# A change to a kernel

A Trainium2 kernel in raw Bass. Each change is traced through the code before it is run; then its result is given, and at the end why.

## The inputs

From the reference program:

~~~python
kernel_name = 'mk_perceiver_d2_seqx_r4_e1a62c'
~~~

The reference program's inputs, by name, type and shape:

~~~text
x: float32 [32, 32, 512]
ctx_512: float32 [32, 257, 128]
L0_xattn_Wq: float32 [2048, 512]
L0_xattn_w_kc_q: float32 [16, 128, 384]
L0_xattn_w_kc_kv: float32 [16, 128, 128]
L0_xattn_W_qr: float32 [16, 384, 64]
L0_xattn_W_kr: float32 [16, 128, 64]
L0_xattn_Wo: float32 [512, 2048]
L0_attn_Wq: float32 [512, 512]
L0_attn_bq: float32 [512]
L0_attn_Wk: float32 [512, 64]
L0_attn_bk: float32 [64]
L0_attn_Wv: float32 [512, 64]
L0_attn_bv: float32 [64]
L0_attn_Wo: float32 [512, 512]
L0_attn_bo: float32 [512]
L0_ffn_SU_ug: float32 [512]
L0_ffn_SU_dp: float32 [2048]
L0_ffn_Wscale_ug: float32 [4096]
L0_ffn_Wscale_dp: float32 [512]
L0_ffn_W_up: float32 [2048, 512]
L0_ffn_W_gate: float32 [2048, 512]
L0_ffn_W_down: float32 [512, 2048]
L1_xattn_Wq: float32 [2048, 512]
L1_xattn_w_kc_q: float32 [16, 128, 384]
L1_xattn_w_kc_kv: float32 [16, 128, 128]
L1_xattn_W_qr: float32 [16, 384, 64]
L1_xattn_W_kr: float32 [16, 128, 64]
L1_xattn_Wo: float32 [512, 2048]
L1_attn_w_qkv: float32 [512, 1536]
L1_attn_w_out: float32 [512, 512]
L1_attn_q_gamma: float32 [32]
L1_attn_k_gamma: float32 [32]
L1_ffn_gate_weight: float32 [32, 512]
L1_ffn_gate_up_proj: float32 [32, 384, 512]
L1_ffn_down_proj: float32 [32, 512, 192]
L1_ffn_layer_alpha: float32 []
~~~

## The kernel

This version passes the check below. Parts that the changes do not touch are left out, as marked.

~~~python
from contextlib import ExitStack
import numpy as np
import concourse.bass as bass
from concourse import mybir
ALU = mybir.AluOpType
ACT = mybir.ActivationFunctionType
F32 = mybir.dt.float32
F32R = mybir.dt.float32r
U32 = mybir.dt.uint32
AX_X = mybir.AxisListType.X
P = 128
BANK = 512
B, S, D = 32, 32, 512
TOK = B * S
NT = TOK // P
BPT = P // S
KD = D // P
L, DC = 257, 128
LC = (L - 1) // P
XH, XK, DCQ, RR = 16, 128, 384, 64
QC = DCQ // P
AH, DH = 16, 32
# ... lines 23 to 25 left out
INTER = 2048
FC = INTER // P
# ... lines 28 to 43 left out
    def __init__(self, sem, base=0):
        self.sem, self.base = sem, base
class Program:
    def __init__(self, eng):
        self.e, self.passed = eng, {}
    def wait_ge(self, signal, n):
        value = signal.base + n
        if n > 0 and self.passed.get(id(signal.sem), 0) < value:
            self.e.wait_ge(signal.sem, value)
            self.passed[id(signal.sem)] = value
class Signals:
    def __init__(self, nc, ctx):
        self.nc, self.ctx, self.sems, self.total = nc, ctx, {}, {}
    def take(self, name, total):
        if name not in self.sems:
            self.sems[name] = self.ctx.enter_context(self.nc.semaphore(f"s_{name}"))
        base = self.total.get(name, 0)
        self.total[name] = base + total
        return Signal(self.sems[name], base)
# ... lines 63 to 65 left out
    return tuple(v[index] for v in pair)
def accumulate(pe, out, pairs, first=True, last=True):
# ... lines 68 to 70 left out
class Shared:
    def __init__(self, nc, ctx, d):
        self.nc, self.d = nc, d
        def keep(name, shape, dt=F32):
            return ctx.enter_context(nc.sbuf_tensor(name, shape, dt))
        banks = ctx.enter_context(nc.psum_tensor("banks", [P, 8, BANK], F32))
        self.psum = lambda first, n=1: banks[:, first:first + n, :].rearrange("p a n -> p (a n)")
        self.x = keep("x", [P, NT, D])
        self.xn = [keep(f"xn{i}", [P, D]) for i in range(3)]
# ... lines 80 to 86 left out
        take = self.signals.take
# ... lines 88 to 93 left out
        self.normed = take("normed", 0)
        self.turned = take("turned", 0)
# ... lines 96 to 115 left out
    def add_rows(self, free):
        self.xn_free.append(free)
        return len(self.xn_free) - 1
    def rows_free(self, eng, use):
        if use >= 3:
            for signal, n in self.xn_free[use - 3]:
                eng.wait_ge(signal, n)
    def normalise(self, dve, g, use):
        i = g % NT
        dve.wait_ge(self.rstd_set, g + 1)
        self.rows_free(dve, use)
        dve.e.tensor_scalar(self.xn[use % 3][:], self.x[:, i, :], self.moments[:, i, 0:1], self.rstd[:, i:i + 1],
                            ALU.subtract, ALU.mult).then_inc(self.normed.sem, 1)
    def turn(self, pe, g, use, bank):
        pe.wait_ge(self.ident_landed, 16)
        pe.wait_ge(self.normed, g + 1)
        buf = self.xn[use % 3]
        for k in range(KD):
            ins = pe.e.transpose(bank[:, k * P:(k + 1) * P], buf[:, k * P:(k + 1) * P], self.ident[:])
        ins.then_inc(self.turned.sem, 1)
class Weights:
    def __init__(self, sh, k, ap, src, n):
        self.sh, self.k, self.ap, self.src, self.n = sh, k, ap, src, n
    def load(self, sp):
        if self.k >= NSLOT:
            for signal, n in self.sh.w_free[self.k - NSLOT]:
                sp.wait_ge(signal, n)
        sp.e.dma_start(self.ap[:, 0:self.n], self.src[:, 0:self.n]).then_inc(self.sh.w_landed[self.k % NSLOT].sem, 16)
    def landed(self, eng):
        eng.wait_ge(self.sh.w_landed[self.k % NSLOT], 16 * (self.k // NSLOT + 1))
class Stage:
    def __init__(self, sh, number, left):
        self.sh, self.g0, self.left = sh, NT * number, left
        take = sh.signals.take
        self.rows = [sh.add_rows([(sh.turned, self.g0 + i + 1)]) for i in range(NT)]
        self.take = take
    def begin(self, eng):
        for signal, n in self.left:
            eng.wait_ge(signal, n)
# ... lines 155 to 158 left out
    def normalise(self, dve, i):
        self.sh.normalise(dve, self.g0 + i, self.rows[i])
    def turn(self, pe, i, bank):
        self.sh.turn(pe, self.g0 + i, self.rows[i], bank)
    def turned(self, eng, i):
        eng.wait_ge(self.sh.turned, self.g0 + i + 1)
# ... lines 165 to 169 left out
    def __init__(self, sh, name, number, left, arena):
        super().__init__(sh, number, left)
        self.name, self.arena = name, arena
        self.after = None
        self.qT = self.sb("qT", [P, NT, XH, P])
    def sb(self, n, shape, dt=F32, arena=None):
        return (arena or self.arena).enter_context(self.sh.nc.sbuf_tensor(f"{self.name}_{n}", shape, dt))
    def queries_done(self, eng):
        for signal, n in self.queries:
            eng.wait_ge(signal, n)
    def attention_memory(self):
        sb, take, sh = self.sb, self.take, self.sh
# ... lines 182 to 188 left out
        self.pT = [tuple(sb(f"pT_{v}{i}", [P, LC, BANK], F32R) for v in ("hi", "lo")) for i in range(2)]
        self.kvs = [tuple(sb(f"kvs_{v}{i}", [P, LC, DC], F32R) for v in ("hi", "lo")) for i in range(2)]
# ... lines 191 to 220 left out
        cols = self.qT[:, b // BPT, :, :].rearrange("p h n -> p (h n)")
# ... lines 222 to 236 left out
        raw, landed, ctx = self.craw[b % 2], self.c_landed[b % 2], self.sh.d["ctx"]
# ... lines 238 to 262 left out
        raw, dst, rot, hw = self.craw[b % 2], self.kv[b % 5], self.rot, DC // 2
# ... lines 264 to 382 left out
        dst, (neg, sums, tail) = self.prob[b % 3], (self.small[b % 4][:, n, :] for n in (1, 2, 3))
# ... lines 384 to 427 left out
        dst, (sums, tail, rec) = self.prob[b % 3], (self.small[b % 4][:, n, :] for n in (2, 3, 4))
# ... lines 429 to 435 left out
class FoldedQueries(LatentAttention):
    def __init__(self, sh, name, number, left, arena):
        super().__init__(sh, name, number, left, arena)
        self.cols, self.width = columns(L0_PACK)
        with ExitStack() as part:
            sb, take = (lambda n, shape, dt=F32: self.sb(n, shape, dt, part)), self.take
            self.hT = tuple(sb(f"hT_{v}", [P, KD, TOK], F32R) for v in ("hi", "lo"))
            self.t1 = [sb(f"t1_{i}", [RR, XK]) for i in range(2)]
            self.t2 = [sb(f"t2_{i}", [P, DC]) for i in range(2)]
            self.mq = [tuple(sb(f"mq_{v}{i}", [P, KD * DC], F32R) for v in ("hi", "lo")) for i in range(2)]
        self.h_hi, self.h_lo = take("h_hi", NT), take("h_lo", NT)
# ... lines 447 to 461 left out
        use = self.small_use[n, h]
# ... lines 463 to 467 left out
    def w(self, h, key, rows=P):
# ... lines 469 to 513 left out
    def ask(self, pe, h):
        pe.wait_ge(self.mq_hi, h + 1)
        pe.wait_ge(self.mq_lo, h + 1)
        pe.wait_ge(self.h_hi, NT)
        pe.wait_ge(self.h_lo, NT)
        for t in range(TOK // BANK):
            pe.wait_ge((self.q0_set, self.q1_set)[t], h - 1)
            accumulate(pe, self.sh.psum((2 * h + t) % 4), [p for k in range(KD) for p in parts(
                cut(self.mq[h % 2], slice(None), slice(k * DC, (k + 1) * DC)), self.tokens(k, t))]).then_inc(self.asked.sem, 1)
# ... lines 523 to 543 left out
    def vector(self, dve):
# ... lines 545 to 550 left out
        for h in range(XH + 3):
# ... lines 552 to 567 left out
            if 0 <= f < XH:
                hi, lo = self.mq[f % 2]
                dve.wait_ge(self.mq_hi, f + 1)
                dve.e.tensor_tensor(lo[:], self.sh.psum(4 + self.small_use[3, f] % 2), hi[:], ALU.subtract).then_inc(self.mq_lo.sem, 1)
# ... lines 572 to 575 left out
    def gpsimd(self, pool):
        for i in range(NT):
            self.root(pool, i)
# ... lines 579 to 597 stand in the diff
        self.ws_hi, self.wq_lo, self.kcq_lo = take("ws_hi", XH), take("wq_lo", XH), take("kcq_lo", XH)
# ... lines 599 to 614 left out
    def w(self, h, key, rows=P):
        a, b = self.cols[key]
        return self.head_w[h].ap[0:rows, a:b]
    def tokens(self, k, t):
        return cut(self.hT, slice(None), k, slice(t * BANK, (t + 1) * BANK))
    def sync(self, sp):
# ... lines 621 to 635 stand in the diff
                self.widen(pe, k)
                if k % 2:
                    self.fold_u(pe, k // 2)
                if k + 2 < n:
                    self.ask(pe, k + 2)
            if k >= 1:
                self.narrow(pe, k - 1)
# ... lines 643 to 651 stand in the diff
        pe.wait_ge(self.wq_lo, h + 1)
        accumulate(pe, self.sh.psum(self.ASK), [p for c in range(KD) for p in parts(
            cut(self.ws[h % 2], slice(None), slice(c * XK, (c + 1) * XK)), self.tokens(c, t))]).then_inc(self.asked.sem, 1)
    def fold_u(self, pe, h):
        bank = self.sh.psum(self.SMALL)
        self.head_w[h].landed(pe)
        if h == 0:
            pe.wait_ge(self.h_hi, NT)
            pe.wait_ge(self.h_lo, NT)
# ... lines 661 to 681 left out
    def narrow(self, pe, k):
# ... lines 683 to 685 left out
        for c in range(QC):
            pe.wait_ge((self.pair_set, self.pair_set, self.rest_set)[c], k + 1)
            ins = pe.e.matmul(self.sh.psum(self.SMALL), self.u[h % 2][:, c, :], self.y[k % 3][:, c, :], start=c == 0,
# ... lines 689 to 695 stand in the diff
        self.split_weights_hi(act, 1)
# ... lines 697 to 704 stand in the diff
            act.wait_ge(self.rest_wide, k + 1)
            self.sh.rows_free(act, self.swap[k])
            buf, hw = self.sh.xn[self.swap[k] % 3], P // 2
            act.e.copy(buf[0:hw, :], self.wide(k, 2)[hw:P, :]).then_inc(self.swapped.sem, 1)
            act.e.copy(buf[hw:P, :], self.wide(k, 2)[0:hw, :]).then_inc(self.swapped.sem, 1)
# ... lines 710 to 724 left out
    def keep_u(self, act, h):
        act.wait_ge(self.u_made, h + 1)
        act.wait_ge(self.narrowed, 2 * (h - 1))
        act.e.copy(self.u[h % 2][:].rearrange("p c n -> p (c n)"),
                   self.sh.psum(self.SMALL)[:, 0:QC * P]).then_inc(self.u_set.sem, 1)
    def split_weights_hi(self, act, h):
        self.head_w[h].landed(act)
        act.wait_ge(self.rest_wide, 2 * (h - 1))
        act.e.copy(self.ws[h % 2][0][:], self.head_w[h].ap[:, 0:KD * XK + DCQ]).then_inc(self.ws_hi.sem, 1)
    def query_hi(self, act, k):
        act.wait_ge(self.asked, k + 1)
# ... lines 736 to 755 stand in the diff
            if k + 2 < n:
                self.query_lo(dve, k + 2)
# ... lines 758 to 763 stand in the diff
        return ap.rearrange("p (c i n) -> p c i n", c=n, n=P)
    def rotate(self, dve, k):
        dve.wait_ge(self.tabs, 32)
        dve.wait_ge(self.pair_wide, k + 1)
        dve.wait_ge(self.pair_set, k - 1)
        for c in range(2):
            dve.e.tensor_tensor(self.by_tile(self.turn_part[k % 2][:, 1 - c, :], 1), self.by_tile(self.wide(k, c), 1),
                                self.table(self.sinq[:, c:c + 1], 1), ALU.mult).then_inc(self.sin_set.sem, 1)
        dve.wait_ge(self.narrowed, k - 2)
        for c, m in ((0, 2), (2, 1)):
# ... lines 774 to 777 left out
            dve.e.tensor_tensor(self.by_tile(out, m), self.by_tile(self.wide(k, c, m), m),
                                self.table(self.cosq[:, c:c + m], m), ALU.mult).then_inc(self.cos_set.sem, 1)
    def query_lo(self, dve, k):
        hi, lo = self.qh[k % 2]
        dve.wait_ge(self.qh_hi, k + 1)
        dve.e.tensor_tensor(lo[:], self.sh.psum(self.ASK), hi[:], ALU.subtract).then_inc(self.qh_lo.sem, 1)
    def kcq_low(self, dve, h):
        at = slice(KD * XK, KD * XK + DCQ)
        dve.wait_ge(self.ws_hi, h + 1)
        dve.e.tensor_tensor(self.ws[h % 2][1][:, at], self.head_w[h].ap[:, at], self.ws[h % 2][0][:, at],
# ... lines 788 to 795 stand in the diff
            pool.wait_ge(self.swapped, 2 * k + 2)
            pool.e.tensor_tensor(self.by_tile(buf[:], 1), self.by_tile(buf[:], 1), self.table(self.sinq[:, 2:3], 1),
                                 ALU.mult).then_inc(self.rest_sin.sem, 1)
            pool.wait_ge(self.sin_set, 2 * k + 2)
            pool.wait_ge(self.cos_set, 2 * k + 1)
            pool.e.tensor_tensor(y[:, 0:2], y[:, 0:2], self.turn_part[k % 2][:],
                                 ALU.add).then_inc(self.pair_set.sem, 1)
            pool.wait_ge(self.rest_sin, k + 1)
            pool.wait_ge(self.cos_set, 2 * k + 2)
            pool.e.tensor_tensor(y[:, 2], y[:, 2], buf[:], ALU.add).then_inc(self.rest_set.sem, 1)
# ... lines 806 to 808 left out
    def wq_low(self, pool, h):
        at = slice(0, KD * XK)
        pool.wait_ge(self.ws_hi, h + 1)
        pool.e.tensor_tensor(self.ws[h % 2][1][:, at], self.head_w[h].ap[:, at], self.ws[h % 2][0][:, at],
                             ALU.subtract).then_inc(self.wq_lo.sem, 1)
class SelfAttention(Stage):
    def __init__(self, sh, name, number, left, arena, groups, normed, left_early):
        super().__init__(sh, number, left)
        self.name, self.groups, self.normed, self.left_early = name, groups, normed, left_early
        self.tpg, self.kw, self.vw = AT // groups, groups * P, groups * P if normed else groups * DH
        kw, vw, take = self.kw, self.vw, self.take
        def sb(n, shape, dt=F32):
            return arena.enter_context(sh.nc.sbuf_tensor(f"{name}_{n}", shape, dt))
        def row_buffers(n):
            return [tuple(sb(f"hT_{v}{i}", [P, KD, P], F32R) for v in ("hi", "lo")) for i in n]
# ... lines 824 to 832 left out
        self.hT = row_buffers(range(2))
        self.w_q, self.w_k, self.w_v = (tuple(sb(f"{key}_{v}", [P, KD, n], F32R) for v in ("hi", "lo"))
                                        for key, n in (("wq", D), ("wk", kw), ("wv", vw)))
# ... lines 836 to 850 left out
        self.h_hi, self.h_lo = take("h_hi", NT), take("h_lo", NT)
        self.tabs = take("attn_tabs", 16 * self.n_tabs)
# ... lines 853 to 856 left out
        self.qkv_made = take("qkv_made", 3 * NT)
# ... lines 858 to 875 left out
        self.projected, self.x_added = take("attn_projected", NT), take("attn_x", NT)
# ... lines 877 to 884 stand in the diff
            ("wv", vw, [(self.w_hi, 3), (self.w_lo, 2)]), ("wo", D, [(self.projected, NT)]))]
        self.w_o = self.w[3].ap[:, 0:KD * D].rearrange("p (k n) -> p k n", k=KD)
        self.bank7 = []
        self.bank7.append(("turn", 0))
        for i in range(NT + 5):
            if i + 1 < NT:
                self.bank7.append(("turn", i + 1))
# ... lines 892 to 908 left out
    def bank7_free(self, pe, what, i):
        use = self.bank7.index((what, i))
# ... lines 911 to 919 left out
    def turn_free(self, pe, what, i):
        use = self.turn_use[what, i]
# ... lines 922 to 932 left out
    def mix_free(self, pe, what, i):
        use = self.mix_use[what, i]
# ... lines 935 to 947 left out
    def begin_early(self, eng):
        for signal, n in self.left_early:
            eng.wait_ge(signal, n)
    def turn_early(self, pe, i):
        self.begin_early(pe)
        self.turn_input(pe, i)
    def halves_hi(self, act):
        self.begin_early(act)
        for n, (w, dst, width) in enumerate(zip(self.w, (self.w_q, self.w_k, self.w_v), (D, self.kw, self.vw))):
# ... lines 957 to 964 left out
        for n, (w, dst, width) in enumerate(((self.w[0], self.w_q, D), (self.w[2], self.w_v, self.vw))):
# ... lines 966 to 969 left out
    def halves_pool(self, pool):
        self.begin_early(pool)
        for tile in (*self.kbd, *self.vbd[0:2]):
            pool.e.memset(tile[:], 0.0).then_inc(self.cleared.sem, 1)
        pool.wait_ge(self.w_hi, 2)
        pool.e.tensor_tensor(self.w_k[1][:], self.w[1].ap[:, 0:KD * self.kw].rearrange("p (k n) -> p k n", k=KD),
                             self.w_k[0][:], ALU.subtract).then_inc(self.wk_lo.sem, 1)
# ... lines 977 to 1037 left out
        for which, what, n, turned in ((0, "q", AT, self.q_turned), (1, "k", self.groups, self.k_turned)):
# ... lines 1039 to 1133 left out
        rows = slice(j * DH, (j + 1) * DH)
# ... lines 1135 to 1178 left out
        hi, lo = self.hT[i % 3]
# ... lines 1180 to 1195 left out
    def norm_sums(self, dve, i):
# ... lines 1197 to 1200 left out
        sums = self.tiny[:, i, 0:2, :]
# ... lines 1202 to 1236 left out
    def mask_scores(self, dve, i):
        dst, mx = self.pr[i % 2], self.tiny[:, i, 4, :]
# ... lines 1239 to 1254 left out
    def gpsimd(self, pool):
        self.begin(pool)
        pool.e.memset(self.vbd[2][:], 0.0).then_inc(self.cleared.sem, 1)
        for i in range(NT + 5):
            if i < NT and self.normed:
                half = self.sh.power[:].rearrange("p (o h) -> p o h", o=1).to_broadcast([P, 2, AH])
# ... lines 1261 to 1278 left out
            if i < NT and self.normed:
                hd = DH // 2
                for w in range(2):
# ... lines 1282 to 1284 left out
                    if i:
                        pool.wait_ge(self.qk_set, 2 * (i - 1) + w + 1)
                    for lo, hi in ((0, hd), (hd, 0)):
# ... lines 1288 to 1296 stand in the diff
        self.down = sb("down", [P, FC, D])
        self.z = sb("z", [P, FC, TOK])
        self.other = self.z[:, FC // 2:FC, :].rearrange("p a n -> p (a n)").rearrange("p (a n) -> p a n", a=FC)
        self.had = sb("had", [P, 2, P])
        self.su_ug, self.su_dp = sb("su_ug", [P, KD]), sb("su_dp", [P, FC])
        self.ws_up, self.ws_gate = sb("ws_up", [P, FC]), sb("ws_gate", [P, FC])
        self.ws_down, self.su = sb("ws_down", [P, D]), sb("su", [P, FC])
# ... lines 1304 to 1320 stand in the diff
        self.ug_made = take("ug_made", 4 * FC)
# ... lines 1322 to 1386 stand in the diff
            unit = self.unit(n)
            for t in range(2):
                self.hx_ready(pe, t)
                accumulate(pe, unit[:, t * BANK:(t + 1) * BANK], [p for k in range(KD) for p in parts(
                    cut(self.ug[n % 3], slice(None), slice(k * P, (k + 1) * P)),
                    cut(self.hT, slice(None), k, slice(t * BANK, (t + 1) * BANK)))]).then_inc(self.ug_made.sem, 1)
# ... lines 1393 to 1419 stand in the diff
            act.wait_ge(self.z_set, a - 1)
            act.e.activation(self.sg[a % 2][:], self.unit(2 * a), ACT.Silu,
# ... lines 1422 to 1427 stand in the diff
    def split_up_hi(self, act, n):
        self.wug[n // 4].landed(act)
# ... lines 1430 to 1457 stand in the diff
            dve.wait_ge(self.ug_made, 4 * a + 4)
# ... lines 1459 to 1487 stand in the diff
                to, one, two, op = self.butterfly_ops(src, dst, stride)[n % 16]
                eng.e.tensor_tensor(to, one, two, op).then_inc(signal.sem, 1)
# ... lines 1490 to 1498 stand in the diff
            self.split_up_lo(pool, 2 * a + 1)
# ... lines 1500 to 1505 stand in the diff
        hi, lo = self.ug[n % 3]
        pool.wait_ge(self.ug_hi, n + 1)
        pool.e.tensor_tensor(lo[:], self.ug_source(n), hi[:], ALU.subtract).then_inc(self.ug_lo.sem, 1)
class Experts(Stage):
    BLOCKS = (TOK * TOPK - NE) // P + NE
# ... lines 1511 to 1516 left out
    def __init__(self, sh, name, number, left, arena, out, left_early):
        super().__init__(sh, number, left)
        self.name, self.out, self.left_early = name, out, left_early
        take, n = self.take, self.BLOCKS
        def sb(n, shape, dt=F32):
            return arena.enter_context(sh.nc.sbuf_tensor(f"{name}_{n}", shape, dt))
        self.rows_of = sh.nc.dram_tensor("moe_rows", (TOK + P, self.WIDE), F32, kind="Internal").ap()
        self.sums = [sh.nc.dram_tensor(f"moe_sums{t}", (TOK + P, D), F32, kind="Internal").ap() for t in range(2)]
        self.h = sb("h", [P, NT, D])
        self.hT = [sb(f"hT{i}", [P, D]) for i in range(2)]
# ... lines 1527 to 1532 left out
        self.steps, self.before = sb("steps", [P, TOPK]), sb("before", [P, P])
        self.number, self.slots = sb("number", [P, 1]), sb("slots", [P, 1])
# ... lines 1535 to 1540 left out
        self.one = sb("one", [P, 8, NT])
        self.held, self.full = sb("held", [P, 1]), sb("full", [P, TOPK])
        self.blocks, self.first, self.last = sb("blocks", [P, 1]), sb("first", [P, 1]), sb("last", [P, 1])
# ... lines 1544 to 1557 left out
        self.sg, self.z = ([sb(f"{key}{i}", [P, EI]) for i in range(2)] for key in ("sg", "z"))
        self.zT = [sb(f"zT{i}", [P, 2, P]) for i in range(2)]
        self.y = [sb(f"y{i}", [P, D]) for i in range(self.NY)]
        self.tabs, self.tri_set = take("moe_tabs", 16 * 10), take("tri_set", 1)
        self.x_kept = take("x_kept", 16 * (NT + 2))
        self.h_kept, self.shares_kept = take("h_kept", 16 * (NT + 1)), take("shares_kept", 48)
# ... lines 1564 to 1599 left out
        for dst, key in ((self.gate[:].rearrange("p k n -> p (k n)"), "gate"), (self.tri[:], "tri"), (self.iota[:], "iota"),
                         (self.places[:], "places"), (self.count_to[:], "count_to"), (self.steps[:], "steps"),
                         (self.before[:], "before"), (self.number[:], "number"), (self.slots[:], "slots")):
# ... lines 1603 to 1642 left out
    def load(self, sp, e):
        sp.e.dma_start(self.w[:, e, :], self.sh.d["experts"][e, :, :]).then_inc(self.w_in[e].sem, 16)
    def begin_early(self, eng):
        for signal, n in self.left_early:
            eng.wait_ge(signal, n)
    EARLY = {8: (0, 1), 9: (2, 3), 10: (4,), 11: (5,), 12: (6,)}
    GROUPS = ((0, 4), (4, NT))
    def rows_early(self, dve, i):
        for t in self.EARLY.get(i, ()):
            self.begin_early(dve)
            self.norm_rows(dve, t)
        if i == 10:
            dve.wait_ge(self.tabs, 16 * 10)
            dve.e.tensor_scalar(self.member[:, :, NE:P], self.tri[:, 0:NT * (P - NE)].rearrange("p (i n) -> p i n", i=NT), 0.0,
                                None, ALU.mult).then_inc(self.early_clear.sem, 1)
            dve.e.tensor_scalar(self.same[:, :, 0:1].rearrange("p i o -> p (i o)"), self.places[:, 0:NT], 0.0, None,
                                ALU.mult).then_inc(self.early_clear.sem, 1)
            dve.e.tensor_scalar(self.lane[:], self.places[:, 0:1], -0.5, None, ALU.add).then_inc(self.lane_set.sem, 1)
        if i == 11:
            self.choose(dve, 0)
        if i == 12:
            self.weigh(dve, 0)
    def turn_early(self, pe, i):
        for t in self.EARLY.get(i - 1, ()):
            self.turn_tile(pe, t)
    def ask_early(self, pe, i):
        for t in self.EARLY.get(i - 1, ()):
            self.ask(pe, t)
    def keep_early(self, act, i):
        if i == 11:
            self.exponents(act, 0)
        for t in self.EARLY.get(i - 1, ()):
            self.keep_tile(act, t)
        if i == 11:
            act.wait_ge(self.tabs, 16 * 10)
            act.e.copy(self.tri_r[:], self.tri[:]).then_inc(self.tri_set.sem, 1)
# ... lines 1679 to 1713 left out
    def ask(self, pe, i):
        pe.wait_ge(self.tabs, 16 * 10)
        pe.wait_ge(self.hT_set, i + 1)
        out = self.sh.psum(2)[:, i * NE:(i + 1) * NE]
        accumulate(pe, out, [(self.hT[i % 2][:, k * P:(k + 1) * P], self.gate[:, k, :]) for k in range(KD)]).then_inc(self.logits.sem, 1)
# ... lines 1719 to 1743 left out
        for half in range(2):
# ... lines 1745 to 1747 left out
    def turn_rows(self, pe, j):
        self.rows_landed(pe, j)
        if j == 0:
            pe.wait_ge(self.planned, 2)
        pe.wait_ge(self.xT_set, j)
        for k in range(KD):
            ins = pe.e.transpose(self.x_bank()[:, k * P:(k + 1) * P], self.xg[j % self.NX][:, k * P:(k + 1) * P], self.sh.ident[:])
        ins.then_inc(self.x_turned.sem, 1)
# ... lines 1756 to 1777 left out
        sh = self.sh
# ... lines 1779 to 1824 left out
    def keep_rows(self, act, j):
        act.wait_ge(self.x_turned, j + 1)
        act.wait_ge(self.hidden_made, j - 1)
        act.e.copy(self.xT[j % 2][:], self.x_bank()).then_inc(self.xT_set.sem, 1)
    def vector(self, dve):
        sh = self.sh
# ... lines 1831 to 1861 left out
        found, half, spare = self.found[:, j:j + 1], self.row_f[:, j:j + 1], self.spare[:, j:j + 1]
# ... lines 1863 to 1911 left out
    def then(self, dve, ins, signal=None):
        signal = signal or self.routing
# ... lines 1914 to 1916 left out
    def choose(self, dve, g):
        (a, b), e = self.GROUPS[g], dve.e
        n, one, pb, top = b - a, self.one[:, :, a:b], self.pb[:, a:b, :], self.top[:, a:b, :]
# ... lines 1920 to 1930 left out
    def weigh(self, dve, g):
        (a, b), e = self.GROUPS[g], dve.e
        one, top, rw, scaled, active, fb, same = (t[:, :, a:b] if t is self.one else t[:, a:b, :] for t in (
# ... lines 1934 to 1989 left out
def build_kernel(nc, d, out):
    with ExitStack() as ctx:
        sh = Shared(nc, ctx, d)
        def stage(kind, name, *more):
            with ExitStack() as arena:
                made = kind(sh, name, len(stages), stages[-1].ends if stages else [], arena, *more)
            stages.append(made)
            return made
# ... lines 1998 to 2005 stand in the diff
            @block.sync
            def _(eng):
                sp = Program(eng)
                for i in range(NT):
                    if i % 3 == 0:
                        stages[0].head_w[i // 3].load(sp)
# ... lines 2012 to 2038 left out
def wide_order():
    half, n = DCQ // 2, np.arange(DCQ)
    return np.concatenate([n[:P], n[half:half + P], n[P:half], n[half + P:]])
def constants():
# ... lines 2043 to 2055 left out
    half, at = DCQ // 2, wide_order()
    first = np.where(at < half, f(-1), f(1)) * sq[:, at]
    turn = np.stack([first[:, P:2 * P], first[:, 0:P], first[:, 2 * P:]], 1)
# ... lines 2059 to 2088 left out
    def padded(a, rows=P):
# ... lines 2090 to 2166 left out
~~~

## The check

Each version is built for the chip and then run in the instruction-level simulator with its race detector on. The run must end, and the outputs must be finite and agree with the reference within bounds. A version can fail by a data race, a semaphore race, a deadlock, NaN or inf, wrong values, a read of memory that it has not written, or a refusal by the build. The simulator fills memory that was never written with NaN and refuses most reads of bytes that still belong to an earlier tile.

## Change 1, to the kernel above

~~~diff
--- before.py
+++ after.py
@@ -579,19 +579,20 @@
         self.begin(pool)
         self.pool_attention(pool)
 class RotatedQueries(LatentAttention):
-    def __init__(self, sh, name, number, left, arena):
+    def __init__(self, sh, name, number, left, arena, left_early):
+        self.left_early = left_early
         super().__init__(sh, name, number, left, arena)
         self.cols, self.width = columns(L1_PACK)
         self.units = [(h, t) for h in range(XH) for t in range(2)]
         with ExitStack() as part:
             sb, take = (lambda n, shape, dt=F32: self.sb(n, shape, dt, part)), self.take
-            self.hT = tuple(sb(f"hT_{v}", [P, KD, TOK], F32R) for v in ("hi", "lo"))
-            self.cosq, self.sinq = sb("cosq", [P, QC, P]), sb("sinq", [P, QC, P])
             self.u = [sb(f"u{i}", [P, QC, DC]) for i in range(2)]
             self.qh = [tuple(sb(f"qh_{v}{i}", [P, BANK], F32R) for v in ("hi", "lo")) for i in range(2)]
-            self.ws = [tuple(sb(f"ws_{v}{i}", [P, KD * XK + DCQ], F32R) for v in ("hi", "lo")) for i in range(2)]
             self.turn_part = [sb(f"turn_part{i}", [P, 2, BANK]) for i in range(2)]
             self.y = [sb(f"y{i}", [P, QC, BANK]) for i in range(3)]
+            self.ws = [tuple(sb(f"ws_{v}{i}", [P, KD * XK + DCQ], F32R) for v in ("hi", "lo")) for i in range(2)]
+            self.cosq, self.sinq = sb("cosq", [P, QC, P]), sb("sinq", [P, QC, P])
+            self.hT = tuple(sb(f"hT_{v}", [P, KD, TOK], F32R) for v in ("hi", "lo"))
         n = len(self.units)
         self.h_hi, self.h_lo = take("h_hi", NT), take("h_lo", NT)
         self.tabs = take("cosq_landed", 32)
@@ -621,15 +622,28 @@
         for h in range(XH):
             self.head_w[h].load(sp)
         self.sync_attention(sp)
+    def begin_early(self, eng):
+        for signal, n in self.left_early:
+            eng.wait_ge(signal, n)
+    def rows_early(self, dve, i):
+        if i == 0:
+            self.begin_early(dve)
+            self.kcq_low(dve, 0)
+            self.kcq_low(dve, 1)
+        self.normalise(dve, i)
+        if i:
+            self.rows_lo(dve, i - 1)
+    def turn_early(self, pe, i):
+        self.turn(pe, i, self.sh.psum(i))
+    def halves_pool(self, pool):
+        self.begin_early(pool)
+        self.wq_low(pool, 0)
+        self.wq_low(pool, 1)
     def tensor(self, pe):
+        self.ask(pe, 0)
+        self.turn_early(pe, NT - 1)
+        self.ask(pe, 1)
         self.begin(pe)
-        for i in range(NT):
-            if i >= 2:
-                pe.wait_ge(self.h_hi, i - 1)
-                pe.wait_ge(self.h_lo, i - 1)
-            self.turn(pe, i, self.sh.psum((3, 7)[i % 2]))
-        self.ask(pe, 0)
-        self.ask(pe, 1)
         n = len(self.units)
         for k in range(n + 1):
             if k < n:
@@ -643,9 +657,8 @@
         self.tensor_attention(pe)
     def ask(self, pe, k):
         h, t = self.units[k]
-        if k == 0:
-            pe.wait_ge(self.h_hi, NT)
-            pe.wait_ge(self.h_lo, NT)
+        pe.wait_ge(self.h_hi, (t + 1) * NT // 2)
+        pe.wait_ge(self.h_lo, (t + 1) * NT // 2)
         pe.wait_ge(self.qh_hi, k)
         pe.wait_ge(self.qh_lo, k)
         pe.wait_ge(self.ws_hi, h + 1)
@@ -689,7 +702,7 @@
                               stop=c == QC - 1)
         ins.then_inc(self.narrowed.sem, 1)
     def scalar(self, act):
-        self.begin(act)
+        self.begin_early(act)
         act.e.dma_start(self.cosq[:].rearrange("p a n -> p (a n)"), self.sh.d["cosq"]).then_inc(self.tabs.sem, 16)
         act.e.dma_start(self.sinq[:].rearrange("p a n -> p (a n)"), self.sh.d["sinq"]).then_inc(self.tabs.sem, 16)
         self.split_weights_hi(act, 0)
@@ -697,8 +710,10 @@
         for i in range(NT):
             self.turned(act, i)
             act.e.copy(self.hT[0][:, :, i * P:(i + 1) * P],
-                       self.sh.psum((3, 7)[i % 2]).rearrange("p (k n) -> p k n", k=KD)).then_inc(self.h_hi.sem, 1)
-        self.query_hi(act, 0)
+                       self.sh.psum(i).rearrange("p (k n) -> p k n", k=KD)).then_inc(self.h_hi.sem, 1)
+            if i == NT - 2:
+                self.begin(act)
+                self.query_hi(act, 0)
         self.query_hi(act, 1)
         n = len(self.units)
         for k in range(n):
@@ -736,20 +751,12 @@
         act.wait_ge(self.rest_wide, k - 1)
         act.e.copy(self.qh[k % 2][0][:], self.sh.psum(self.ASK)).then_inc(self.qh_hi.sem, 1)
     def vector(self, dve):
-        self.normalise(dve, 0)
-        self.normalise(dve, 1)
+        self.rows_lo(dve, NT - 2)
+        self.normalise(dve, NT - 1)
         self.begin(dve)
-        for i in range(NT):
-            if i + 2 < NT:
-                self.normalise(dve, i + 2)
-            dve.wait_ge(self.h_hi, i + 1)
-            dve.e.tensor_tensor(self.hT[1][:, :, i * P:(i + 1) * P],
-                                self.sh.psum((3, 7)[i % 2]).rearrange("p (k n) -> p k n", k=KD),
-                                self.hT[0][:, :, i * P:(i + 1) * P], ALU.subtract).then_inc(self.h_lo.sem, 1)
-        self.kcq_low(dve, 0)
         self.query_lo(dve, 0)
+        self.rows_lo(dve, NT - 1)
         self.query_lo(dve, 1)
-        self.kcq_low(dve, 1)
         n = len(self.units)
         for k in range(n):
             self.rotate(dve, k)
@@ -758,6 +765,10 @@
             if k % 2 and k // 2 + 2 < XH:
                 self.kcq_low(dve, k // 2 + 2)
         self.vector_attention(dve)
+    def rows_lo(self, dve, i):
+        dve.wait_ge(self.h_hi, i + 1)
+        dve.e.tensor_tensor(self.hT[1][:, :, i * P:(i + 1) * P], self.sh.psum(i).rearrange("p (k n) -> p k n", k=KD),
+                            self.hT[0][:, :, i * P:(i + 1) * P], ALU.subtract).then_inc(self.h_lo.sem, 1)
     def table(self, ap, n):
         return ap.rearrange("p c (i n) -> p c i n", i=1).to_broadcast([P, n, BANK // P, P])
     def by_tile(self, ap, n):
@@ -788,8 +799,6 @@
                             ALU.subtract).then_inc(self.kcq_lo.sem, 1)
     def gpsimd(self, pool):
         self.begin(pool)
-        self.wq_low(pool, 0)
-        self.wq_low(pool, 1)
         for k in range(len(self.units)):
             buf, y = self.sh.xn[self.swap[k] % 3], self.y[k % 3]
             pool.wait_ge(self.tabs, 32)
@@ -877,8 +886,8 @@
         self.x_biased = take("x_biased", 0 if normed else NT)
         self.x_done = self.x_added if normed else self.x_biased
         self.ends = [(self.x_done, NT)]
-        if normed:
-            self.projected_all = [(self.qkv_made, 3 * NT), (self.copied, 2 * NT), (self.v_set, NT), (self.qk_set, 2 * NT)]
+        self.projected_all = [(self.qkv_made, 3 * NT), (self.copied, 2 * NT), (self.v_set, NT), (self.qk_set, 2 * NT)] if normed else [
+            (self.qkv_made, 3 * NT), (self.qkv_set, 3 * NT)]
         self.after = None
         self.w = [sh.add_weights(sh.d[f"{name}_{key}"], KD * n, free) for key, n, free in (
             ("wq", D, [(self.w_hi, 1), (self.w_lo, 1)]), ("wk", kw, [(self.w_hi, 2), (self.wk_lo, 1)]),
@@ -1288,9 +1297,10 @@
                         pool.e.tensor_tensor(self.part_s[w][:, :, lo:lo + hd], q[:, :, hi:hi + hd],
                                              self.across(self.sing[:, w, lo:lo + hd]), ALU.mult).then_inc(self.turned_pool.sem, 1)
 class HadamardFfn(Stage):
-    def __init__(self, sh, name, number, left, arena):
+    def __init__(self, sh, name, number, left, arena, left_early):
         super().__init__(sh, number, left)
-        self.name = name
+        self.name, self.left_early = name, left_early
+        self.after = None
         take = self.take
         def sb(n, shape, dt=F32):
             return arena.enter_context(sh.nc.sbuf_tensor(f"{name}_{n}", shape, dt))
@@ -1304,17 +1314,18 @@
         self.ug = [tuple(sb(f"ug_{v}{i}", [P, KD * P], F32R) for v in ("hi", "lo")) for i in range(3)]
         self.sg = [sb(f"sg{i}", [P, TOK]) for i in range(2)]
         self.hT = tuple(sb(f"hT_{v}", [P, KD, TOK], F32R) for v in ("hi", "lo"))
-        self.hs = self.z[:, 4:8, :]
-        self.room = {(t, v): self.z[:, 8 * t + 2 * v:8 * t + 2 * v + 2, :].rearrange("p a n -> p (a n)")
-                     .rearrange("p (k n) -> p k n", k=KD) for t in range(2) for v in range(2)}
+        self.hs, self.sums = ([self.sg[n][:, i * BANK:(i + 1) * BANK].rearrange("p (k n) -> p k n", k=KD) for i in range(2)]
+                              for n in range(2))
+        self.half = sb("half", [P, KD, P])
+        self.moved = self.half[:].rearrange("p k n -> p (k n)")
         self.stages = [(self.down[:], self.other, 1), (self.other, self.down[:], 2), (self.down[:], self.other, 4),
                        (self.other, self.down[:], 8)]
         self.tabs = take("ffn_tabs", 16 * 6)
         self.scaled = take("ffn_scaled", 1)
         self.h_scaled = take("h_scaled", NT)
-        self.h_mixed, self.h_kept = take("h_mixed", 8), take("h_kept", 8)
-        self.h_summed = take("h_summed", 16)
-        self.hx_hi, self.hx_lo_pool, self.hx_lo_dve = take("hx_hi", 2), take("hx_lo_pool", 1), take("hx_lo_dve", 1)
+        self.h_mixed, self.h_kept = take("h_mixed", NT), take("h_kept", NT)
+        self.h_summed = take("h_summed", 4 * NT)
+        self.hx_hi, self.hx_lo = take("hx_hi", NT), take("hx_lo_dve", NT)
         self.down_mixed, self.down_kept = take("down_mixed", FC), take("down_kept", FC)
         self.down_pool, self.down_dve = take("down_pool", 32), take("down_dve", 32)
         self.ug_hi, self.ug_lo = take("ug_hi", 2 * FC), take("ug_lo", 2 * FC)
@@ -1322,65 +1333,92 @@
         self.gated, self.z_set = take("gated", FC), take("z_set", FC)
         self.downed, self.x_moved = take("downed", NT), take("x_moved", 2 * NT)
         self.ends = [(self.x_moved, 2 * NT)]
+        self.widened = [(self.ug_made, 4 * FC), (self.z_set, FC)]
         self.wd = [sh.add_weights(sh.d["wdT"][q], 4 * D, [(self.down_mixed, 4 * q + 4)]) for q in range(FC // 4)]
         self.wug = [sh.add_weights(sh.d["wug"][q], 4 * KD * P, [(self.ug_hi, 4 * q + 4), (self.ug_lo, 4 * q + 4)])
                     for q in range(FC // 2)]
-        self.out_rows = [sh.add_rows([(self.x_moved, 2 * i + 2)]) for i in range(NT)]
     def butterfly_ops(self, src, dst, stride):
         n = src.shape[1]
         return [(dst[:, at + (stride if op == ALU.subtract else 0), :], src[:, at, :], src[:, at + stride, :], op)
                 for at in range(n) if not at & stride for op in (ALU.add, ALU.subtract)]
     def hx_ready(self, eng, t):
-        eng.wait_ge(self.hx_hi, t + 1)
-        eng.wait_ge((self.hx_lo_pool, self.hx_lo_dve)[t], 1)
+        for signal in (self.hx_hi, self.hx_lo):
+            eng.wait_ge(signal, (t + 1) * NT // 2)
     def down_stage(self, eng, s):
         eng.wait_ge(self.down_pool, 8 * s)
         eng.wait_ge(self.down_dve, 8 * s)
     def unit(self, n):
         return self.sh.psum(2 * (n % 4), 2)
+    def begin_early(self, eng):
+        for signal, n in self.left_early:
+            eng.wait_ge(signal, n)
+    EARLY = {8: (0, 1), 9: (2, 3), 10: (4,), 11: (5,), 12: (6,)}
+    def rows_early(self, dve, i):
+        for t in self.EARLY.get(i, ()):
+            self.normalise(dve, t)
+        for t in self.EARLY.get(i - 1, ()):
+            self.scale_rows(dve, t)
+        for t in self.EARLY.get(i - 2, ()):
+            self.sum_rows(dve, t)
+        for t in self.EARLY.get(i - 2, ()):
+            self.rows_lo(dve, t)
+    def turn_early(self, pe, i):
+        for t in self.EARLY.get(i - 1, ()):
+            self.turn_rows(pe, t)
+    def ask_early(self, pe, i):
+        for t in self.EARLY.get(i - 1, ()):
+            self.transform_rows(pe, t)
+    def keep_early(self, act, i):
+        for t in self.EARLY.get(i - 2, ()):
+            self.rows_hi(act, t)
+        for t in self.EARLY.get(i - 1, ()):
+            self.keep_rows(act, t)
     def sync(self, sp):
         d = self.sh.d
-        self.wd[0].load(sp)
-        self.wd[1].load(sp)
-        self.begin(sp)
         for dst, key in ((self.su_ug[:], "su_ug"), (self.had[:].rearrange("p a n -> p (a n)"), "had"), (self.su_dp[:], "su_dp"),
                          (self.ws_up[:], "ws_up"), (self.ws_gate[:], "ws_gate")):
             sp.e.dma_start(dst, d[key]).then_inc(self.tabs.sem, 16)
         sp.e.dma_start(self.ws_down[:], d["ws_down"].to_broadcast([P, D])).then_inc(self.tabs.sem, 16)
-        for w in (*self.wd[2:], *self.wug):
+        for w in (*self.wd, *self.wug):
             w.load(sp)
     def tensor(self, pe):
+        self.turn_rows(pe, NT - 2)
+        self.transform_rows(pe, NT - 2)
         self.begin(pe)
-        for i in range(NT):
-            pe.wait_ge(self.h_scaled, i - 1)
-            self.turn(pe, i, self.sh.psum(6 + i % 2))
-        pe.wait_ge(self.tabs, 16 * 6)
-        for t in range(TOK // BANK):
-            pe.wait_ge(self.h_scaled, 4 * t + 4)
-            for k in range(KD):
-                n = 4 * t + k
-                pe.wait_ge(self.h_kept, n - 3)
-                pe.e.matmul(self.sh.psum(n % 4), self.had[:, 0, :], self.hs[:, k, t * BANK:(t + 1) * BANK], start=True,
-                            stop=True).then_inc(self.h_mixed.sem, 1)
-        for q, w in enumerate(self.wd):
-            w.landed(pe)
-            for a in range(4):
-                n = 4 * q + a
-                pe.wait_ge(self.down_kept, n - 1)
-                pe.e.matmul(self.sh.psum(4 + n % 2), self.had[:, 1, :], w.ap[:, a * D:(a + 1) * D], start=True,
-                            stop=True).then_inc(self.down_mixed.sem, 1)
+        self.turn_rows(pe, NT - 1)
+        self.fold_down(pe, 0)
+        self.transform_rows(pe, NT - 1)
+        for q in range(1, FC // 4):
+            self.fold_down(pe, q)
+        self.widen_and_down(pe)
+    def turn_rows(self, pe, i):
+        self.begin_early(pe)
+        pe.wait_ge(self.h_scaled, i - 1)
+        self.turn(pe, i, self.sh.psum(i % 2))
+    def transform_rows(self, pe, i):
+        pe.wait_ge(self.h_scaled, i + 1)
+        pe.wait_ge(self.h_kept, i)
+        pe.e.matmul(self.sh.psum(2), self.had[:, 0, :], self.hs[i % 2].rearrange("p k n -> p (k n)"), start=True,
+                    stop=True).then_inc(self.h_mixed.sem, 1)
+    def fold_down(self, pe, q):
+        w = self.wd[q]
+        w.landed(pe)
+        for a in range(4):
+            n = 4 * q + a
+            pe.wait_ge(self.down_kept, n - 1)
+            pe.e.matmul(self.sh.psum(4 + n % 2), self.had[:, 1, :], w.ap[:, a * D:(a + 1) * D], start=True,
+                        stop=True).then_inc(self.down_mixed.sem, 1)
+    def widen_and_down(self, pe):
         for n in range(2 * FC):
             if n == 0:
-                pe.wait_ge(self.h_kept, 6)
+                pe.wait_ge(self.h_scaled, NT)
             elif n == 1:
-                pe.wait_ge(self.h_kept, 8)
+                pe.wait_ge(self.h_kept, NT)
             elif n == 2:
                 pe.wait_ge(self.down_kept, FC)
-            elif n == 3:
-                pe.wait_ge(self.h_scaled, NT)
-            elif n % 2 == 0:
+            elif n > 3 and n % 2 == 0:
                 pe.wait_ge(self.gated, n // 2 - 1)
-            else:
+            elif n > 3:
                 pe.wait_ge(self.z_set, n // 2 - 1)
             pe.wait_ge(self.ug_hi, n + 1)
             pe.wait_ge(self.ug_lo, n + 1)
@@ -1393,27 +1431,27 @@
         self.down_stage(pe, 4)
         pe.wait_ge(self.gated, FC - 1)
         for i in range(NT):
-            if i == 2:
-                pe.wait_ge(self.z_set, FC)
             pe.wait_ge(self.z_set, FC)
             accumulate(pe, self.sh.psum(i), [(self.z[:, a, i * P:(i + 1) * P], self.down[:, a, :])
                                              for a in range(FC)]).then_inc(self.downed.sem, 1)
+            if i:
+                self.after.turn_early(pe, i - 1)
     def scalar(self, act):
+        self.rows_hi(act, NT - 3)
+        self.keep_rows(act, NT - 2)
+        self.rows_hi(act, NT - 2)
         self.begin(act)
-        for t in range(2):
-            for k in range(KD):
-                n = 4 * t + k
-                act.wait_ge(self.h_mixed, n + 1)
-                act.e.copy(self.room[t, 0][:, k, :], self.sh.psum(n % 4)).then_inc(self.h_kept.sem, 1)
         for q in range(FC // 4):
             for n in range(4 * q, 4 * q + 4):
                 act.wait_ge(self.down_mixed, n + 1)
                 act.e.copy(self.down[:, n, :], self.sh.psum(4 + n % 2)).then_inc(self.down_kept.sem, 1)
-            if q < 2:
-                act.wait_ge(self.h_summed, 8 * q + 8)
-                act.e.copy(self.hT[0][:, :, q * BANK:(q + 1) * BANK], self.room[q, 0]).then_inc(self.hx_hi.sem, 1)
+            if q == 0:
+                self.keep_rows(act, NT - 1)
+            elif q == 1:
+                self.rows_hi(act, NT - 1)
         self.split_up_hi(act, 0)
         act.wait_ge(self.tabs, 16 * 6)
+        act.wait_ge(self.hx_lo, NT)
         for a in range(FC):
             self.split_up_hi(act, 2 * a + 1)
             act.wait_ge(self.ug_made, 4 * a + 2)
@@ -1422,6 +1460,13 @@
                              scale=self.ws_gate[:, a:a + 1]).then_inc(self.gated.sem, 1)
             if a + 1 < FC:
                 self.split_up_hi(act, 2 * a + 2)
+    def keep_rows(self, act, i):
+        act.wait_ge(self.h_mixed, i + 1)
+        act.wait_ge(self.hx_lo, i - 1)
+        act.e.copy(self.sums[i % 2].rearrange("p k n -> p (k n)"), self.sh.psum(2)).then_inc(self.h_kept.sem, 1)
+    def rows_hi(self, act, i):
+        act.wait_ge(self.h_summed, 4 * i + 4)
+        act.e.copy(self.hT[0][:, :, i * P:(i + 1) * P], self.sums[i % 2]).then_inc(self.hx_hi.sem, 1)
     def ug_source(self, n):
         at = (((n // 2) % 2) * 2 + 1 - n % 2) * KD * P
         return self.wug[n // 4].ap[:, at:at + KD * P]
@@ -1430,28 +1475,17 @@
         act.wait_ge(self.ug_made, 2 * (n - 2))
         act.e.copy(self.ug[n % 3][0][:], self.ug_source(n)).then_inc(self.ug_hi.sem, 1)
     def vector(self, dve):
-        self.normalise(dve, 0)
-        self.normalise(dve, 1)
+        self.scale_rows(dve, NT - 2)
+        self.normalise(dve, NT - 1)
+        self.sum_rows(dve, NT - 3)
+        self.rows_lo(dve, NT - 3)
+        self.sum_rows(dve, NT - 2)
+        self.scale_rows(dve, NT - 1)
+        self.rows_lo(dve, NT - 2)
         self.begin(dve)
-        dve.wait_ge(self.tabs, 16 * 6)
         dve.e.tensor_tensor(self.su[:], self.ws_up[:], self.su_dp[:], ALU.mult).then_inc(self.scaled.sem, 1)
-        for i in range(NT):
-            if i + 2 < NT:
-                self.normalise(dve, i + 2)
-            scale = self.su_ug[:].rearrange("p (k o) -> p k o", o=1).to_broadcast([P, KD, P])
-            self.turned(dve, i)
-            dve.e.tensor_tensor(self.hs[:, :, i * P:(i + 1) * P], self.sh.psum(6 + i % 2).rearrange("p (k n) -> p k n", k=KD),
-                                scale, ALU.mult).then_inc(self.h_scaled.sem, 1)
-        for t in range(2):
-            dve.wait_ge(self.h_kept, 4 * t + 4)
-            for dst, one, two, op in self.butterfly_ops(self.room[t, 0], self.room[t, 1], 1):
-                dve.e.tensor_tensor(dst, one, two, op).then_inc(self.h_summed.sem, 1)
-            dve.wait_ge(self.h_summed, 8 * t + 4)
-            for dst, one, two, op in self.butterfly_ops(self.room[t, 1], self.room[t, 0], 2):
-                dve.e.tensor_tensor(dst, one, two, op).then_inc(self.h_summed.sem, 1)
-        cols = slice(BANK, 2 * BANK)
-        dve.wait_ge(self.hx_hi, 2)
-        dve.e.tensor_tensor(self.hT[1][:, :, cols], self.room[1, 0], self.hT[0][:, :, cols], ALU.subtract).then_inc(self.hx_lo_dve.sem, 1)
+        self.sum_rows(dve, NT - 1)
+        self.rows_lo(dve, NT - 1)
         done = 0
         for a in range(FC):
             dve.wait_ge(self.scaled, 1)
@@ -1459,29 +1493,45 @@
             dve.wait_ge(self.gated, a + 1)
             if a >= FC // 2:
                 self.down_stage(dve, 4)
-            else:
-                self.hx_ready(dve, 0)
-                self.hx_ready(dve, 1)
             dve.e.scalar_tensor_tensor(out=self.z[:, a, :], in0=self.unit(2 * a + 1), scalar=self.su[:, a:a + 1],
                                        in1=self.sg[a % 2][:], op0=ALU.mult, op1=ALU.mult).then_inc(self.z_set.sem, 1)
             done = self.sum_down(dve, done, 1, self.down_dve)
         for i in range(NT):
-            use = self.out_rows[i]
-            buf = self.sh.xn[use % 3]
-            self.sh.rows_free(dve, use)
+            if i:
+                self.after.rows_early(dve, i - 1)
             dve.wait_ge(self.downed, i + 1)
-            dve.e.tensor_tensor(buf[:], self.sh.psum(i), self.ws_down[:], ALU.mult).then_inc(self.x_moved.sem, 1)
+            dve.e.tensor_tensor(self.moved, self.sh.psum(i), self.ws_down[:], ALU.mult).then_inc(self.x_moved.sem, 1)
             dve.wait_ge(self.x_moved, 2 * i + 1)
-            dve.e.tensor_tensor(self.sh.x[:, i, :], self.sh.x[:, i, :], buf[:], ALU.add).then_inc(self.x_moved.sem, 1)
+            dve.e.tensor_tensor(self.sh.x[:, i, :], self.sh.x[:, i, :], self.moved, ALU.add).then_inc(self.x_moved.sem, 1)
             dve.wait_ge(self.x_moved, 2 * i + 2)
             self.next_statistics(dve, i)
+    def scale_rows(self, dve, i):
+        scale = self.su_ug[:].rearrange("p (k o) -> p k o", o=1).to_broadcast([P, KD, P])
+        dve.wait_ge(self.tabs, 16 * 6)
+        self.turned(dve, i)
+        dve.wait_ge(self.h_mixed, i - 1)
+        dve.e.tensor_tensor(self.hs[i % 2], self.sh.psum(i % 2).rearrange("p (k n) -> p k n", k=KD), scale,
+                            ALU.mult).then_inc(self.h_scaled.sem, 1)
+    def sum_rows(self, dve, i):
+        rows, half, e, n = self.sums[i % 2], self.half, dve.e, 4 * i
+        dve.wait_ge(self.h_kept, i + 1)
+        e.tensor_tensor(half[:, 0::2, :], rows[:, 0::2, :], rows[:, 1::2, :], ALU.add).then_inc(self.h_summed.sem, 1)
+        e.tensor_tensor(half[:, 1::2, :], rows[:, 0::2, :], rows[:, 1::2, :], ALU.subtract).then_inc(self.h_summed.sem, 1)
+        dve.wait_ge(self.h_summed, n + 2)
+        e.tensor_tensor(rows[:, 0:2, :], half[:, 0:2, :], half[:, 2:4, :], ALU.add).then_inc(self.h_summed.sem, 1)
+        e.tensor_tensor(rows[:, 2:4, :], half[:, 0:2, :], half[:, 2:4, :], ALU.subtract).then_inc(self.h_summed.sem, 1)
+        dve.wait_ge(self.h_summed, n + 4)
+    def rows_lo(self, dve, i):
+        cols = slice(i * P, (i + 1) * P)
+        dve.wait_ge(self.hx_hi, i + 1)
+        dve.e.tensor_tensor(self.hT[1][:, :, cols], self.sums[i % 2], self.hT[0][:, :, cols],
+                            ALU.subtract).then_inc(self.hx_lo.sem, 1)
+        dve.wait_ge(self.hx_lo, i + 1)
     def sum_down(self, eng, done, parity, signal):
         for n in range(done, min(done + 9, 64)):
             if n % 2 == parity:
                 if n < 16:
                     eng.wait_ge(self.down_kept, FC)
-                    self.hx_ready(eng, 0)
-                    self.hx_ready(eng, 1)
                 else:
                     self.down_stage(eng, n // 16)
                 src, dst, stride = self.stages[n // 16]
@@ -1490,9 +1540,6 @@
         return done + 9
     def gpsimd(self, pool):
         self.begin(pool)
-        cols = slice(0, BANK)
-        pool.wait_ge(self.hx_hi, 1)
-        pool.e.tensor_tensor(self.hT[1][:, :, cols], self.room[0, 0], self.hT[0][:, :, cols], ALU.subtract).then_inc(self.hx_lo_pool.sem, 1)
         self.split_up_lo(pool, 0)
         done = 0
         for a in range(FC):
@@ -1500,6 +1547,7 @@
             if a + 1 < FC:
                 self.split_up_lo(pool, 2 * a + 2)
             done = self.sum_down(pool, done, 0, self.down_pool)
+        self.after.halves_pool(pool)
         for i in range(NT):
             self.next_root(pool, i)
     def split_up_lo(self, pool, n):
@@ -1998,8 +2046,8 @@
         stages = []
         first = stage(FoldedQueries, "L0x")
         first.after = stage(SelfAttention, "L0a", KVH, False, first.mixed_all)
-        stage(HadamardFfn, "L0f")
-        second = stage(RotatedQueries, "L1x")
+        first.after.after = stage(HadamardFfn, "L0f", first.after.projected_all)
+        second = first.after.after.after = stage(RotatedQueries, "L1x", first.after.after.widened)
         second.after = stage(SelfAttention, "L1a", AT, True, second.mixed_all)
         second.after.after = stage(Experts, "L1f", out, second.after.projected_all)
         with nc.Block() as block:
~~~

### Trace

1. Hunks in order.
 - L1x (`RotatedQueries`) gains `left_early`. Its SBUF order becomes u, qh, turn_part, y, ws, cosq/sinq, hT.
 - L1x gains `rows_early`, `turn_early` and `halves_pool`. `tensor` starts with ask 0, turn 7, ask 1. Turns move from banks 3/7 to `psum(i)`.
 - `ask` waits for `h_hi`/`h_lo` at 4 or 8 by half.
 - L1x `scalar` starts on `begin_early`, and `begin` comes after tile 6. `vector` and `gpsimd` lose the parts done early.
 - L0a (`SelfAttention`) gets `projected_all` in the non-normed case.
 - L0f (`HadamardFfn`) takes `left_early` and `after`. hs and sums live in sg, and `half` (2 KiB) is new. Semaphore totals change, `widened` is added and `out_rows` goes.
 - L0f `sync` loses two early loads and `self.begin(sp)`.
 - L0f PE, ACT and DVE work is split per tile. Pool calls `after.halves_pool`.
 - `build_kernel` chains the stages.

2. L0f tile schedule. `EARLY` is {8:(0,1), 9:(2,3), 10:(4,), 11:(5,), 12:(6,)}, and the L0a loops are `range(NT + 5)`, so i ends at 12. DVE at i=12 normalises 6, scales 5, sums 4 and lows 4. `vector` then scales 6, normalises 7, sums and lows 5, sums 6, scales 7, lows 6, and after `begin` sums and lows 7. PE turns and transforms 0..5 early, then 6 and 7. ACT keeps 0..5 and casts 0..4 early; `scalar` does hi 5, keep 6, hi 6, keep 7, hi 7. Every tile occurs once, in ascending order per semaphore.

3. Can that order lock? At i=10 DVE scales 2 and 3: turn 3 needs `h_scaled` 2, set at i=9, and scale 3 needs `h_mixed` 2, from i=9. Transform 3 needs `h_kept` 3; keep 2 needs `hx_lo` 1, which follows sums 0 and 1 and `rows_hi(0)`. ACT issues hi 0, hi 1, keep 2, keep 3. In the tail, scale 7 needs turn 7, which needs `h_scaled` 6; PE reaches it after `begin(pe)`, whose `x_biased` 8 needs neither scale 7 nor turn 7. Keep 7 follows `down_kept` 4, and PE issues `fold_down(0)` before transform 7. No cycle appears in the printed lines.

4. Reuse of the two-deep buffers. `hs[i % 2]` is guarded by `h_mixed` i-1, `sums[i % 2]` by `hx_lo` i-1, bank 2 by `h_kept` i, and turn banks 0/1 by `h_scaled` i-1. `half` is read and written on DVE alone: `sum_rows` waits at n+2 and n+4, so the next sum starts after the previous has finished. ACT writes sg 0 with Silu only after `hx_lo` 8, which also follows the last read of hs.

5. First wide units: unit 0 (banks 0,1) waits `h_scaled` 8, unit 1 (2,3) `h_kept` 8, unit 2 (4,5) `down_kept` 16, unit 3 (6,7) no longer has a wait of its own. Its banks are not used by L0f before, and `begin(pe)` stands for the earlier stage.

6. L1x memory against the end of L0f, with offsets from a common arena start. L1x: qT 64 KiB, u 3, qh 8, turn_part 8, y 18, so ws starts at 101 KiB and takes 14, the tables 3, hT 32, ending at 150. L0f: down 32, z to 96, had 1, small vectors, ws_down to about 99.4, su, ug 12, sg 8, hT 32, then half from about 151. Early L1x writes touch 101 to 150 KiB only. What lies there is ug, sg and hT, dead at `widened` = `ug_made` 64 and `z_set` 16. The live down, z, ws_down and half are missed. qh overlaps z, but `query_hi(0)` and `query_lo(0)` both follow `begin`.

7. Banks in that tail. Turn i goes to `psum(i)` after `normed`, which DVE issues after its read of bank i, so bank i has been drained. `ask(0)` waits only `h_lo` 4, so it needs ASK to be bank 3 rather than 7. The definition is left out; old turns in 3 and 7 and the bank-sized ASK and SMALL fit that. `ask(1)` waits `qh_hi` 1 and `qh_lo` 1, which cover the bank read by both engines. The DVE order low 6, normalise 7, query 0, low 7, query 1 meets ACT's hi 6, query 0, hi 7, query 1 without a cycle.

8. L0f tables. Who orders `sp.e.dma_start(dst, d[key])` into su_ug, had, su_dp, ws_up and ws_gate, and the one into ws_down? Before, `self.begin(sp)` stood ahead of them, waiting for the end of L0a. That wait is removed, and no `self.begin_early(sp)` replaces it. The only early wait on L0f's first work is `self.begin_early(pe)` in `turn_rows`, on another queue. The weight loads, whose slot waits might delay SP, come after the tables now.

9. What lies under them? The tables sit at about 96 to 99.4 KiB of the arena. L0a's arena starts at the same address, since each `stage` closes its own. Its hT, `w_q` (16 KiB for both halves), `w_k`, `w_v` and attention buffers are stacked without gaps; that it reaches past 96 KiB cannot be totalled from the print, but L0f's need for `projected_all` before its writes at 111 to 153 KiB indicates that it does. If so, 96 to 99 KiB holds L0a bytes in use at least until the projections finish. L0x's attention buffers above its 64 KiB qT may lie there too.

10. Could SP already be late enough? L0a's four weight loads wait only for slots freed by earlier weights. L0a's `sync` is left out; a wait there for its own tables would concern L0x's end, not L0a's projections. After issuing its loads SP is free to run ahead, and the Trainium skill states that engines run independently and synchronise only through semaphores. A DMA starts as soon as the sequencer issues it. So the table writes have no printed edge to L0a's reads and writes of those bytes, and `scale_rows` waits `tabs` 96 only for the consumer side.

11. Remaining places: `self.moved` is a view of `half`, with waits 2i+1 and 2i+2 on `x_moved` around it. Removing `out_rows` leaves the xn rotation with turns only, each freed by `turned`. The operands are F32 or F32R on legal engines, and Pool touches SBUF only. SBUF growth is 2 KiB and its total cannot be formed. Whether L0a's banks 0 to 2 are free at i=9 rests on unseen lines.

12. Weighing. The tile order, semaphore counts and L1x overlay hold. The strongest fault is the removed `self.begin(sp)`: six DMAs into an arena region the preceding stage likely still uses, with nothing ordering them. The race detector would be expected to report it, ahead of any wrong value. The reservation is L0a's unseen layout and `sync`. The forecast is a data race.

Verdict before the run: it fails with a data race (chance of passing: 33 in 100).

### Result

The version passed the check.

## Why change 1 passed

A near version deadlocked:

~~~text
DeadlockException: Deadlock detected!
simulate(): machine quiescent with 29 timeline(s) still parked — deadlock:
  core 0 I-18702: parked on SemWait { wait: SyncWait { sync_type: semaphore, id: 180, ant_name: Some("s_h_mixed"), wait_mode: sem_ge_imm, wait_value: Some(8), wait_reg: None }, receive_overhead_ns: 4 }
  core 0 I-22505: parked on SemWait { wait: SyncWait { sync_type: semaphore, id: 181, ant_name: Some("s_h_kept"), wait_mode: sem_ge_imm, wait_value: Some(8), wait_reg: None }, receive_overhead_ns: 7 }
[cut]
~~~

From that version to this one:

~~~diff
--- before.py
+++ after.py
@@ -1432,6 +1432,4 @@
         pe.wait_ge(self.gated, FC - 1)
         for i in range(NT):
-            if i == 2:
-                pe.wait_ge(self.z_set, FC)
             pe.wait_ge(self.z_set, FC)
             accumulate(pe, self.sh.psum(i), [(self.z[:, a, i * P:(i + 1) * P], self.down[:, a, :])
@@ -1440,7 +1438,7 @@
                 self.after.turn_early(pe, i - 1)
     def scalar(self, act):
-        for i in range(NT - 3, NT - 1):
-            self.rows_hi(act, i)
-            self.keep_rows(act, i + 1)
+        self.rows_hi(act, NT - 3)
+        self.keep_rows(act, NT - 2)
+        self.rows_hi(act, NT - 2)
         self.begin(act)
         for q in range(FC // 4):
@@ -1448,5 +1446,7 @@
                 act.wait_ge(self.down_mixed, n + 1)
                 act.e.copy(self.down[:, n, :], self.sh.psum(4 + n % 2)).then_inc(self.down_kept.sem, 1)
-            if q == 1:
+            if q == 0:
+                self.keep_rows(act, NT - 1)
+            elif q == 1:
                 self.rows_hi(act, NT - 1)
         self.split_up_hi(act, 0)
~~~

The riskiest place is the last tile, where PE and ACT must interleave two chains. PE issues `self.fold_down(pe, 0)` before `self.transform_rows(pe, NT - 1)`. Inside the fold, `pe.wait_ge(self.down_kept, n - 1)` needs `down_kept` 1 at n = 2 and 2 at n = 3, and only ACT's copies raise it.

The near version called `self.keep_rows(act, i + 1)` with i = 6 before those copies. That call waits for `h_mixed` 8, which only `transform_rows` for tile 7 supplies. PE stops at fold n = 2, ACT never copies, and the cycle closes. The message fits: I-18702 is parked on `s_h_mixed` 8, a value that only `keep_rows` of tile 7 awaits. I-22505, on `s_h_kept` 8, is likely DVE's `sum_rows` of tile 7, since PE cannot reach its own such wait. PE's wait would be among the cut lines.

Here `if q == 0: self.keep_rows(act, NT - 1)` follows four down copies. PE finishes fold 0, transform 7 needs `h_scaled` 8 and `h_kept` 7, both independent of the fold, and ACT then keeps tile 7. The next fold, n = 4, needs `down_kept` 3, which ACT raises before it keeps tile 7. The deciding rule comes from the code: each engine's stream is in order, so a wait must not stand ahead of the increments its supplier needs.

On a chip. No chip run of this version is shown, and a pass in the simulator leaves that open.

The trace in hindsight. Steps 9 and 12 went wrong. Step 8 is true: the removal of `self.begin(sp)` ahead of the table loads is real. Step 10 is right that no printed edge replaces it. But the race also needed L0a to use the bytes at 96 to 99.4 KiB while unordered with those DMAs. Step 9 took this from L0f's need for `projected_all` before its writes at 111 to 153 KiB. That wait guards L0a's banks 0 to 2, and says nothing about the table bytes. Step 9 itself admitted that the total could not be formed, yet step 12 let the guess decide. The run reported no race in this version, so the suspected fault is not one the detector found; whether order or layout prevents it is not printed.

Step 3 touched the true risk, saying that keep 7 follows `down_kept` 4, but did not test `pe.wait_ge(self.down_kept, n - 1)` inside the fold. Running n = 0 to 4 against ACT's order would have shown why that position matters. Step 11 is wrong that the xn rotation holds turns only: L1x also takes xn buffers through `self.swap[k]`. The offsets in step 6 and the counts in steps 2 and 4 recount correctly.

To carry over. When a tile's tail work is interleaved with a ring-buffered chain on two in-order engines, run both orders together and check that neither waits ahead of the increments the other needs. A wait removed ahead of a plain DMA into float32 SBUF tables makes that DMA itself race only if the same bytes are in use by the other side; an overlap shown at other offsets does not show it.
